# A change to a kernel

A Trainium2 kernel in raw Bass. Each change is traced through the code before it is run; then its result is given, and at the end why.

## The inputs

From the reference program:

~~~python
kernel_name = 'mk_perceiver_d2_seqx_r2_81bd69'
~~~

The reference program's inputs, by name, type and shape:

~~~text
x: float32 [4, 128, 512]
ctx_1024: float32 [4, 2048, 512]
mask_BxS2_bk0: bool [4, 2048]
L0_xattn_Wq: float32 [512, 512]
L0_xattn_bq: float32 [512]
L0_xattn_Wk: float32 [512, 512]
L0_xattn_bk: float32 [512]
L0_xattn_Wv: float32 [512, 512]
L0_xattn_bv: float32 [512]
L0_xattn_Wo: float32 [512, 512]
L0_xattn_bo: float32 [512]
L0_attn_mask: bool [1024, 1024]
L0_attn_Wq: float32 [512, 512]
L0_attn_bq: float32 [512]
L0_attn_Wk: float32 [512, 512]
L0_attn_bk: float32 [512]
L0_attn_Wv: float32 [512, 512]
L0_attn_bv: float32 [512]
L0_attn_Wo: float32 [512, 512]
L0_attn_bo: float32 [512]
L0_ffn_clip_x: float32 [1]
L0_ffn_clip_down: float32 [1]
L0_ffn_w_gate: float32 [1408, 512]
L0_ffn_w_up: float32 [1408, 512]
L0_ffn_w_down: float32 [512, 1408]
L1_xattn_ln_x_g: float32 [512]
L1_xattn_ln_x_b: float32 [512]
L1_xattn_ln_l_g: float32 [512]
L1_xattn_ln_l_b: float32 [512]
L1_xattn_Wq: float32 [512, 1024]
L1_xattn_Wkv: float32 [512, 2048]
L1_xattn_Wout: float32 [1024, 512]
L1_xattn_ln_o_g: float32 [512]
L1_xattn_ln_o_b: float32 [512]
L1_attn_W_qkv: float32 [1536, 512]
L1_attn_b_qkv: float32 [1536]
L1_ffn_w1: float32 [512, 2048]
L1_ffn_b1: float32 [2048]
L1_ffn_w2: float32 [2048, 512]
L1_ffn_b2: float32 [512]
~~~

## The kernel

This version passes the check below. Parts that the changes do not touch are left out, as marked.

~~~python
from contextlib import ExitStack
import concourse.bass as bass
from concourse import mybir
P = 128
B = 4
D = 512
KT = D // P
SKV = 2048
CH = 512
NCH = B * SKV // CH
H = 16
F0 = 1408
# ... lines 13 to 15 left out
BANK = 512
EPS = 1e-5
X_SCALE = 16.0
W_SCALE = 64.0
UNSCALE = 1.0 / (X_SCALE * W_SCALE)
# ... lines 21 to 25 left out
F16 = mybir.dt.float16
# ... lines 27 to 33 left out
def at_least(c, n):
    return c >= n if isinstance(c, int) else True
def before_last(c, n):
    return c + n < NCH if isinstance(c, int) else True
def batch_of(c):
    return c // (SKV // CH)
# ... lines 40 to 42 left out
    def sb(self, name, shape, dt=F32):
        return self.ctx.enter_context(self.nc.sbuf_tensor(f"{self.prefix}_{name}", shape, dt))
    def sem(self, name):
        SPENT.append(self.nc.alloc_semaphore(f"{self.prefix}_{name}"))
        return SPENT[-1]
# ... lines 48 to 52 left out
def layer_norm(nc, g, name, src, z, zT=None, affine=None, loads=()):
    with ExitStack() as ctx:
# ... lines 55 to 60 left out
        with nc.Block() as block:
            @block.sync
            def _(sp):
                load(sp, loads)
# ... lines 65 to 89 left out
            def _(act):
                act.wait_ge(var_done, 1)
                nc.scalar.activation(std[:], veps[:], ACT.Sqrt).then_inc(std_done, 1)
                if zT is not None:
                    for k in (0, 1):
# ... lines 95 to 97 left out
                        else:
                            nc.scalar.activation(zT[:, k, :], g.PS[:, k, :], ACT.Identity,
                                                 bias=affine[1][:, k:k + 1], scale=affine[0][:, k:k + 1])\
# ... lines 101 to 112 left out
    for dst, src, sem in loads:
        sp.dma_start(dst, src).then_inc(sem, 16)
def transpose_rows(nc, g, name, src, dst, tiles):
    with ExitStack() as ctx:
        m = Memory(nc, ctx, name)
        turned, copied_a, copied_v = m.sem("turned"), m.sem("copied_a"), m.sem("copied_v")
        with nc.Block() as block:
            @block.tensor
            def _(pe):
                for k in range(tiles):
                    for b in range(B):
                        t = nc.tensor.transpose(g.PS[:, k, b * P:(b + 1) * P],
                                                src[:, b, k * P:(k + 1) * P], g.ident[:])
                    t.then_inc(turned, 1)
            @block.scalar
            def _(act):
                for k in range(0, tiles, 2):
                    act.wait_ge(turned, k + 1)
                    nc.scalar.copy(dst[:, k, :], g.PS[:, k, :]).then_inc(copied_a, 1)
            @block.vector
            def _(dve):
                for k in range(1, tiles, 2):
                    dve.wait_ge(turned, k + 1)
                    nc.vector.tensor_copy(dst[:, k, :], g.PS[:, k, :]).then_inc(copied_v, 1)
def add_product(nc, g, name, a, w, bias, loaded):
    with ExitStack() as ctx:
# ... lines 139 to 142 left out
        with nc.Block() as block:
            @block.tensor
            def _(pe):
# ... lines 146 to 150 left out
                pe.wait_ge(loaded, 32)
# ... lines 152 to 159 left out
            def _(act):
                for k in (0, 2):
                    act.wait_ge(turned, k + 1)
                    nc.scalar.copy(aT[:, k, :], g.PS[:, k, :]).then_inc(copied_a, 1)
            @block.vector
            def _(dve):
# ... lines 166 to 168 left out
                dve.wait_ge(loaded, 32)
                for b in range(B):
                    nc.vector.tensor_tensor(g.x[:, b, :], g.x[:, b, :], bias[:], ALU.add).then_inc(based, 1)
# ... lines 172 to 174 left out
                    nc.vector.tensor_tensor(g.x[:, b, :], g.PS[:, 4 + b, :], g.x[:, b, :], ALU.add)\
                        .then_inc(added, 1)
def context_attention_0(nc, g, d):
# ... lines 178 to 213 stand in the diff
                    pe.wait_ge(loaded, 48)
                    for f in range(KT):
                        for k in range(KT):
# ... lines 217 to 222 stand in the diff
                        act.wait_ge(w_in[i], 16)
                        nc.scalar.activation(hi[:], w_raw[:, i, :], ACT.Copy, scale=W_SCALE).then_inc(w_hi_done, 1)
                    act.wait_ge(scaled, 1)
                    for f in range(KT):
# ... lines 227 to 239 stand in the diff
                    nc.vector.tensor_scalar(bqs[:], bq[:], DH ** -0.5, None, ALU.mult).then_inc(scaled, 1)
                    for i, (hi, lo) in enumerate(((wk_hi, wk_lo), (wv_hi, wv_lo))):
                        dve.wait_ge(w_hi_done, i + 1)
# ... lines 243 to 449 stand in the diff
                        for i, j in ((0, 0), (0, 1), (1, 0)):
                            for k in range(KT):
                                x = (c_hi, c_lo)[j][e]
                                if n < 4:
                                    mm = nc.tensor.matmul(out, wk[i][:, k, n * P:(n + 1) * P], x[:, k, :],
                                                          start=(step == 0), stop=(step == 11))
                                else:
                                    t = n - 4
                                    mm = nc.tensor.matmul(out, x[:, k, t * P:(t + 1) * P], wv[i][:, k, :],
# ... lines 459 to 484 stand in the diff
                                mm = nc.tensor.matmul(out, p[:, u % 4, h * P:(h + 1) * P],
                                                      v[e][:, t, 8 * half + h, :],
                                                      start=(u < 2 and h == 0 and step == 0),
                                                      stop=(u >= 6 and h == 7 and step == 2),
# ... lines 489 to 509 stand in the diff
            wo, bo, out_loaded = s.sb("wo", [P, KT, D]), s.sb("bo", [P, D]), s.sem("out_loaded")
            rec, bv = s.sb("rec", [P, B, H]), s.sb("bv", [P, D])
            loaded, rec_done, mul_done, a_done = s.sem("loaded"), s.sem("rec_done"), s.sem("mul_done"), s.sem("a_done")
            with nc.Block() as block:
                @block.sync
                def _(sp):
                    load(sp, [(bv[:], d["L0x_bv"].broadcast_to([P, D]), loaded),
                              (wo[:].rearrange("p k n -> p (k n)"), d["L0x_woT"], out_loaded),
                              (bo[:], d["L0x_bo"].broadcast_to([P, D]), out_loaded)])
                @block.vector
                def _(dve):
                    nc.vector.reciprocal(rec[:], acc[:, :, :, W - 1]).then_inc(rec_done, 1)
# ... lines 522 to 526 left out
                    dve.wait_ge(loaded, 16)
# ... lines 528 to 531 left out
def linear_attention_0(nc, g, d):
    DH, HG, W = D // H, 4, 33
    with ExitStack() as ctx:
# ... lines 535 to 538 left out
        with ExitStack() as sub:
# ... lines 540 to 542 left out
            bias, bv = s.sb("bias", [P, 2, KT]), s.sb("bv", [P, D])
            ex, pos = s.sb("ex", [P, 2 * KT, D]), s.sb("pos", [P, 2 * KT, D])
            w_in = [s.sem(f"w_in{i}") for i in range(3)]
            product, neg_done, exp_done, pos_done, phi_done = s.sem("product"), s.sem("neg_done"), s.sem("exp_done"), s.sem("pos_done"), s.sem("phi_done")
            cleared, v_done = s.sem("cleared"), s.sem("v_done")
# ... lines 548 to 555 left out
                def _(sp):
                    load(sp, [(g.gate_raw[:], d["w_gate"], g.gate_in)])
                @block.gpsimd
                def _(pool):
                    nc.gpsimd.memset(q[:], 0.0).then_inc(cleared, 1)
                    nc.gpsimd.memset(v[:, :, :, W - 1:W], 1.0).then_inc(cleared, 1)
# ... lines 562 to 578 left out
                def _(act):
                    for n in range(2 * KT):
                        act.wait_ge(neg_done, n + 1)
                        nc.scalar.activation(ex[:, n, :], ex[:, n, :], ACT.Exp).then_inc(exp_done, 1)
# ... lines 583 to 617 left out
        with ExitStack() as sub:
# ... lines 619 to 621 left out
            tri_in, scores, masked = s.sem("tri_in"), s.sem("scores"), s.sem("masked")
            outputs, den_done, rec_done, a_done = s.sem("outputs"), s.sem("den_done"), s.sem("rec_done"), s.sem("a_done")
# ... lines 624 to 627 left out
                def _(sp):
                    load(sp, [(tri[:], d["tri"], tri_in),
                              (wo[:].rearrange("p k n -> p (k n)"), d["L0a_woT"], out_loaded),
                              (bo[:], d["L0a_bo"].broadcast_to([P, D]), out_loaded)])
# ... lines 632 to 693 left out
        before = {"w_gate": 0, "w_up": FT0, "w_down": 2 * FT0}
        with nc.Block() as block:
            @block.sync
            def _(sp):
                sp.wait_ge(int_done, before["w_up"])
                sp.dma_start(raw[0][:], d["w_down"]).then_inc(loaded[0], 16)
                load(sp, loads)
# ... lines 701 to 763 left out
        scaled, w_hi_done, w_lo_done = m.sem("scaled"), m.sem("w_hi_done"), m.sem("w_lo_done")
# ... lines 765 to 780 left out
        clip_in, clip_exp, step, top_done, all_done = m.sem("clip_in"), m.sem("clip_exp"), m.sem("step"), m.sem("top_done"), m.sem("all_done")
        zq_done, turned, copied_a, copied_v = m.sem("zq_done"), m.sem("turned"), m.sem("copied_a"), m.sem("copied_v")
        gates, ups, sil_done, h_done, hmax_done = m.sem("gates"), m.sem("ups"), m.sem("sil_done"), m.sem("h_done"), m.sem("hmax_done")
        ones_set, diag_done, spread, spread_out = m.sem("ones_set"), m.sem("diag_done"), m.sem("spread"), m.sem("spread_out")
# ... lines 785 to 789 left out
            def _(sp):
                sp.dma_start(clip[:, 0:1], d["clip_x"].broadcast_to([P, 1])).then_inc(clip_in, 16)
                sp.dma_start(clip[:, 1:2], d["clip_down"].broadcast_to([P, 1])).then_inc(clip_in, 16)
# ... lines 793 to 921 left out
def context_attention_1(nc, g, d):
    HF, DH, W = 2, 64, 65
    FT = H // HF
    NT = CH // P
    UNITS = 16
    GQ = 4
    RING, S0, O0 = 3, 3, 5
# ... lines 929 to 942 left out
        q_hi, q_lo = m_.sb("q_hi", [P, B, FT, HF * P], F16), m_.sb("q_lo", [P, B, FT, HF * P], F16)
        acc, top = m_.sb("acc", [P, B, H, W]), m_.sb("top", [P, B, H])
# ... lines 945 to 957 left out
                loaded, made = s2.sem("loaded"), s2.sem("made")
# ... lines 959 to 976 left out
            qf = s.sb("qf", [P, FT, D])
            product, q_done = s.sem("product"), s.sem("q_done")
            cleared, hi_done, lo_done, x_hi_done, x_lo_done = (s.sem("cleared"), s.sem("hi_done"), s.sem("lo_done"),
                                                              s.sem("x_hi_done"), s.sem("x_lo_done"))
            with nc.Block() as block:
                @block.gpsimd
                def _(pool):
                    nc.gpsimd.memset(q_hi[:], 0.0).then_inc(cleared, 1)
                    nc.gpsimd.memset(q_lo[:], 0.0).then_inc(cleared, 1)
                    nc.gpsimd.tensor_scalar(x_hi[1][:], lT[:], X_SCALE, 0.0, ALU.mult, ALU.add).then_inc(x_hi_done, 1)
# ... lines 987 to 1040 left out
            cf = s.sb("cf", [P, NT, D])
# ... lines 1042 to 1049 left out
            p_hi, p_lo = s.sb("p_hi", [P, 4, BANK], F16), s.sb("p_lo", [P, 4, BANK], F16)
# ... lines 1051 to 1076 left out
            loaded, mask_in = s.sem("loaded"), [s.sem("mask_in0"), s.sem("mask_in1")]
            with ExitStack() as sub2:
                s2 = Memory(nc, sub2, "a1s")
                k_product, k_hi_done, k_lo_done = s2.sem("k_product"), s2.sem("k_hi_done"), s2.sem("k_lo_done")
                v_product, v_hi_done, v_lo_done = s2.sem("v_product"), s2.sem("v_hi_done"), s2.sem("v_lo_done")
                ones_set, plain, ctop_done, topb_done, top_done = (s2.sem("ones_set"), s2.sem("plain"), s2.sem("ctop_done"),
                                                                   s2.sem("topb_done"), s2.sem("top_done"))
                diag_done, scores, exp_done = s2.sem("diag_done"), s2.sem("scores"), s2.sem("exp_done")
                p_hi_done, p_lo_done, outputs, acc_done = (s2.sem("p_hi_done"), s2.sem("p_lo_done"), s2.sem("outputs"),
                                                          s2.sem("acc_done"))
                with nc.Block() as block:
                    @block.sync
                    def _(sp):
                        load(sp, [(cf[:].rearrange("p t n -> p (t n)"), d["ctx"][0], loaded),
                                  (mask8[0][:], d["maskrow"][0].broadcast_to([P, CH]), mask_in[0])])
# ... lines 1092 to 1218 left out
            k_product, k_hi_done, k_lo_done = s.sem("k_product"), s.sem("k_hi_done"), s.sem("k_lo_done")
# ... lines 1220 to 1223 left out
            scores, exp_done, p_hi_done, p_lo_done = s.sem("scores"), s.sem("exp_done"), s.sem("p_hi_done"), s.sem("p_lo_done")
            outputs, scaled, acc_done, passed = s.sem("outputs"), s.sem("scaled"), s.sem("acc_done"), s.sem("passed")
# ... lines 1226 to 1255 left out
                    def gate():
                        pool.sem_inc(passed, 1)
# ... lines 1258 to 1393 left out
                    def context_lo(c, e, k):
                        dve.wait_ge(x_hi_done, 4 * c + k + 1)
                        nc.vector.tensor_tensor(x_lo[e][:, k, :], xf[:, k % 2, :], x_hi[e][:, k, :], ALU.subtract)\
                            .then_inc(x_lo_done, 1)
# ... lines 1398 to 1445 left out
                    def p_low(c, v):
                        dve.wait_ge(p_hi_done, UNITS * c + v + 1)
                        nc.vector.tensor_tensor(p_lo[:, v % 4, :], pf[:, v % 2, :], p_hi[:, v % 4, :], ALU.subtract)\
                            .then_inc(p_lo_done, 1)
# ... lines 1450 to 1603 left out
                def _(sp):
                    sp.dma_start(w[:].rearrange("p k n -> p (k n)"), d["L1x_wo"]).then_inc(w_in, 16)
                    sp.dma_start(go[:], d["L1x_go"].broadcast_to([P, D])).then_inc(w_in, 16)
                    sp.dma_start(bo[:], d["L1x_bo"].broadcast_to([P, D])).then_inc(w_in, 16)
# ... lines 1608 to 1626 left out
                def _(dve):
                    dve.wait_ge(w_in, 48)
                    for b in range(B):
                        nc.vector.tensor_tensor(g.x[:, b, :], g.x[:, b, :], bo[:], ALU.add).then_inc(base_done, 1)
                @block.scalar
                def _(act):
                    for b in range(B):
                        act.wait_ge(product, b + 1)
                        nc.scalar.copy(o[:, b, :], g.PS[:, b, :]).then_inc(o_done, 1)
# ... lines 1636 to 1644 left out
def self_attention_1(nc, g, d):
    DH, HG, W = D // H, 4, 33
# ... lines 1647 to 1719 left out
                def _(act):
                    for f in range(KT):
                        act.wait_ge(turned, f + 1)
                        nc.scalar.activation(qT[:, f, :], g.PS[:, f, :], ACT.Copy, scale=DH ** -0.5).then_inc(q_out, 1)
# ... lines 1724 to 1751 left out
            scores, top_done, less_done, exp_done = (s.sem(n) for n in ("scores", "top_done", "less_done", "exp_done"))
# ... lines 1753 to 1829 left out
def fixed_point_ffn_1(nc, g, d):
    ONE = 256.0
    with ExitStack() as ctx:
# ... lines 1833 to 1852 left out
        outputs, o_done, or_done, x_done = m.sem("outputs"), m.sem("o_done"), m.sem("or_done"), m.sem("x_done")
        with nc.Block() as block:
# ... lines 1855 to 1880 left out
            def _(act):
                act.wait_ge(based, 3)
                def first(f):
# ... lines 1884 to 1886 left out
                    nc.scalar.activation(u[:, f % R, :], g.PS[:, f % 4, :], ACT.Identity, bias=b1s[:, f:f + 1],
                                         scale=ONE).then_inc(u_done, 1)
# ... lines 1889 to 1957 left out
def program(nc, d, out):
    SPENT.clear()
    with ExitStack() as ctx:
# ... lines 1961 to 1963 left out
        g.PS = ctx.enter_context(nc.psum_tensor("PS", [P, 8, BANK], F32))
        loaded, made = m.sem("loaded"), m.sem("made")
        with nc.Block() as block:
            @block.sync
            def _(sp):
                sp.dma_start(g.x[:], d["x"].rearrange("b p n -> p b n")).then_inc(loaded, 16)
                sp.dma_start(g.ident[:], d["ident"]).then_inc(loaded, 16)
                sp.wait_ge(loaded, 32)
            @block.vector
            def _(dve):
                dve.wait_ge(loaded, 32)
                nc.vector.tensor_copy(g.identb[:], g.ident[:]).then_inc(made, 1)
                dve.wait_ge(made, 1)
# ... lines 1977 to 1999 left out
            def _(sp):
                sp.dma_start(out.rearrange("b p n -> p b n"), g.x[:]).then_inc(stored, 16)
                sp.wait_ge(stored, 16)
def laid_out(inputs):
    import numpy as np
    a = {k: np.asarray(v) for k, v in inputs.items()}
    def rows(w):
        k = w.shape[0] // P
        return np.ascontiguousarray(w.reshape(k, P, -1).transpose(1, 0, 2).reshape(P, -1))
    def column(v):
# ... lines 2010 to 2015 stand in the diff
    freqs = (1.0 / np.float32(10000.0) ** (np.arange(0, 32, 2, dtype=np.float32) / np.float32(32))).astype(np.float32)
    ang = i.astype(np.float32)[:, None] * freqs[None, :]
    d = {
# ... lines 2019 to 2023 left out
        "ctxT": np.ascontiguousarray(ctx.reshape(NCH, CH, KT, P).transpose(0, 3, 2, 1).reshape(NCH, P, KT * CH)),
        "ctx": np.ascontiguousarray(ctx.reshape(NCH, CH // P, P, D).transpose(0, 2, 1, 3).reshape(NCH, P, KT * CH)),
        "maskrow": np.ascontiguousarray(a["mask_BxS2_bk0"].reshape(NCH, 1, CH)),
# ... lines 2027 to 2033 stand in the diff
        "L0a_bq": column(a["L0_attn_bq"]), "L0a_bk": column(a["L0_attn_bk"]),
        "L0a_bv": row(a["L0_attn_bv"]), "L0a_bo": row(a["L0_attn_bo"]),
# ... lines 2036 to 2061 left out
~~~

## The check

Each version is built for the chip and then run in the instruction-level simulator with its race detector on. The run must end, and the outputs must be finite and agree with the reference within bounds. A version can fail by a data race, a semaphore race, a deadlock, NaN or inf, wrong values, a read of memory that it has not written, or a refusal by the build. The simulator fills memory that was never written with NaN and refuses most reads of bytes that still belong to an earlier tile. The race detector takes semaphore waits and drains, with what follows from them, as order. Queue order serves between TensorE's matmuls and transposes, except in the row-tile case below; on another engine it does not order a compute instruction's write after an earlier compute instruction's read, whatever the distance. It also counts as data races, when nothing orders them, two engines on one PSUM bank and 32-partition quadrant, reads included; two matmuls from different row tiles of one tiling mode into one bank and quadrant; and two Pool instructions in which different Q7 cores both read or both write the same 16 partitions, the cores being counted from each operand's start partition. A wait on an engine's compute instruction covers its earlier compute instructions. Most reads of SBUF or PSUM bytes last written under another tensor's name are refused, padding included.

## Change 1, to the kernel above

~~~diff
--- before.py
+++ after.py
@@ -178,36 +178,60 @@
     DH, HG, W = D // H, 4, 33
     UNITS = 8
     S0, J0, O0 = 0, 4, 6
+    ROWS = 3 * DH + 2
+    COPIES = 3 * HG
+    MIN_ON_DVE = (2, 6)
+    LOW_ON_POOL = (3, 7)
     with ExitStack() as ctx:
         m = Memory(nc, ctx, "a0")
-        q_hi, q_lo = m.sb("q_hi", [P, B, KT, HG * P], F16), m.sb("q_lo", [P, B, KT, HG * P], F16)
+        qs = m.sb("qs", [P, HG, KT, D], F16)
         acc = m.sb("acc", [P, B, H, W])
         wk_hi, wk_lo = m.sb("wk_hi", [P, KT * D], F16), m.sb("wk_lo", [P, KT * D], F16)
         wv_hi, wv_lo = m.sb("wv_hi", [P, KT * D], F16), m.sb("wv_lo", [P, KT * D], F16)
-        bk = m.sb("bk", [P, KT])
         wk = [w[:].rearrange("p (k n) -> p k n", k=KT) for w in (wk_hi, wk_lo)]
         wv = [w[:].rearrange("p (k n) -> p k n", k=KT) for w in (wv_hi, wv_lo)]
         cf = [m.sb(f"cf{i}", [P, KT * CH]) for i in range(2)]
         loaded_c = [m.sem("loaded_c0"), m.sem("loaded_c1")]
+        qs_in = m.sem("qs_in")
         with ExitStack() as sub:
             s = Memory(nc, sub, "a0q")
             z, zT = s.sb("z", [P, B, D]), s.sb("zT", [P, KT, D])
             wq, bq, qf = s.sb("wq", [P, KT, D]), s.sb("bq", [P, KT]), s.sb("qf", [P, KT, D])
-            bqs = s.sb("bqs", [P, KT])
+            q_hi, q_lo = s.sb("q_hi", [P, KT, D], F16), s.sb("q_lo", [P, KT, D], F16)
+            bqs, bkm = s.sb("bqs", [P, KT]), s.sb("bkm", [P, KT, HG])
+            cq = s.sb("cq", [HG, KT, D])
+            cq_hi, cq_lo = s.sb("cq_hi", [HG, KT, D], F16), s.sb("cq_lo", [HG, KT, D], F16)
             loaded, product, q_done = s.sem("loaded"), s.sem("product"), s.sem("q_done")
             w_raw, w_in = s.sb("w_raw", [P, 2, KT * D]), [s.sem("w_in0"), s.sem("w_in1")]
             w_hi_done, w_lo_done = s.sem("w_hi_done"), s.sem("w_lo_done")
             layer_norm(nc, g, "a0ln", g.x, z, zT,
                        loads=[(wq[:].rearrange("p k n -> p (k n)"), d["L0x_wqT"], loaded),
-                              (bq[:], d["L0x_bq"], loaded), (bk[:], d["L0x_bk"], loaded)]
+                              (bq[:], d["L0x_bq"], loaded), (bkm[:], d["L0x_bkm"], loaded)]
                        + [(w_raw[:, 0, :], d["L0x_wkT"], w_in[0]), (w_raw[:, 1, :], d["L0x_wvT"], w_in[1])]
                        + [(cf[e][:], d["ctxT"][e], loaded_c[e]) for e in range(2)])
-            cleared, hi_done, lo_done, scaled = s.sem("cleared"), s.sem("hi_done"), s.sem("lo_done"), s.sem("scaled")
+            hi_done, lo_done, scaled = s.sem("hi_done"), s.sem("lo_done"), s.sem("scaled")
+            key_bias, cq_done, cq_hi_done, cq_lo_done = (s.sem("key_bias"), s.sem("cq_done"), s.sem("cq_hi_done"),
+                                                         s.sem("cq_lo_done"))
+            cleared = s.sem("cleared")
             with nc.Block() as block:
+                @block.sync
+                def _(sp):
+                    sp.wait_ge(hi_done, KT)
+                    for j in range(HG):
+                        r = slice(j * DH, (j + 1) * DH)
+                        sp.dma_start(qs[0:DH, j, :, :], q_hi[r, :, :]).then_inc(qs_in, 16)
+                        sp.dma_start(qs[2 * DH:3 * DH, j, :, :], q_hi[r, :, :]).then_inc(qs_in, 16)
+                    sp.wait_ge(lo_done, KT)
+                    for j in range(HG):
+                        sp.dma_start(qs[DH:2 * DH, j, :, :], q_lo[j * DH:(j + 1) * DH, :, :]).then_inc(qs_in, 16)
+                    sp.wait_ge(cq_hi_done, 1)
+                    sp.wait_ge(cq_lo_done, 1)
+                    for j in range(HG):
+                        sp.dma_start(qs[3 * DH:3 * DH + 1, j, :, :], cq_hi[j:j + 1, :, :]).then_inc(qs_in, 16)
+                        sp.dma_start(qs[3 * DH + 1:ROWS, j, :, :], cq_lo[j:j + 1, :, :]).then_inc(qs_in, 16)
+                    sp.wait_ge(qs_in, 16 * 5 * HG)
                 @block.gpsimd
                 def _(pool):
-                    nc.gpsimd.memset(q_hi[:], 0.0).then_inc(cleared, 1)
-                    nc.gpsimd.memset(q_lo[:], 0.0).then_inc(cleared, 1)
                     nc.gpsimd.memset(acc[:], 0.0).then_inc(cleared, 1)
                 @block.tensor
                 def _(pe):
@@ -217,6 +241,10 @@
                             mm = nc.tensor.matmul(g.PS[:, f, :], wq[:, k, f * P:(f + 1) * P], zT[:, k, :],
                                                   start=(k == 0), stop=(k == KT - 1))
                         mm.then_inc(product, 1)
+                    for f in range(KT):
+                        pe.wait_ge(q_done, f + 1)
+                        nc.tensor.matmul(g.PS[0:HG, 4 + f, :], bkm[:, f, :], qf[:, f, :], start=True, stop=True)\
+                            .then_inc(key_bias, 1)
                 @block.scalar
                 def _(act):
                     for i, hi in enumerate((wk_hi, wv_hi)):
@@ -227,13 +255,10 @@
                         act.wait_ge(product, f + 1)
                         nc.scalar.activation(qf[:, f, :], g.PS[:, f, :], ACT.Identity, bias=bqs[:, f:f + 1],
                                              scale=DH ** -0.5).then_inc(q_done, 1)
-                    act.wait_ge(cleared, 2)
-                    act.wait_ge(q_done, KT)
-                    for f in range(KT):
-                        for h in range(HG):
-                            r = slice(h * DH, (h + 1) * DH)
-                            nc.scalar.copy(q_hi[r, :, f, h * P:(h + 1) * P],
-                                           qf[r, f, :].rearrange("p (b n) -> p b n", b=B)).then_inc(hi_done, 1)
+                        act.wait_ge(q_done, f + 1)
+                        nc.scalar.copy(q_hi[:, f, :], qf[:, f, :]).then_inc(hi_done, 1)
+                    act.wait_ge(cq_done, 1)
+                    nc.scalar.copy(cq_hi[:], cq[:]).then_inc(cq_hi_done, 1)
                 @block.vector
                 def _(dve):
                     dve.wait_ge(loaded, 48)
@@ -243,207 +268,229 @@
                         nc.vector.scalar_tensor_tensor(out=lo[:], in0=w_raw[:, i, :], scalar=W_SCALE, in1=hi[:],
                                                        op0=ALU.mult, op1=ALU.subtract).then_inc(w_lo_done, 1)
                     for f in range(KT):
-                        for h in range(HG):
-                            r = slice(h * DH, (h + 1) * DH)
-                            dve.wait_ge(hi_done, f * HG + h + 1)
-                            nc.vector.tensor_tensor(q_lo[r, :, f, h * P:(h + 1) * P],
-                                                    qf[r, f, :].rearrange("p (b n) -> p b n", b=B),
-                                                    q_hi[r, :, f, h * P:(h + 1) * P], ALU.subtract)\
-                                .then_inc(lo_done, 1)
+                        dve.wait_ge(hi_done, f + 1)
+                        nc.vector.tensor_tensor(q_lo[:, f, :], qf[:, f, :], q_hi[:, f, :], ALU.subtract)\
+                            .then_inc(lo_done, 1)
+                    dve.wait_ge(key_bias, KT)
+                    nc.vector.tensor_scalar(cq[:], g.PS[0:HG, 4:8, :], 1.0, None, ALU.add).then_inc(cq_done, 1)
+                    dve.wait_ge(cq_hi_done, 1)
+                    nc.vector.tensor_tensor(cq_lo[:], cq[:], cq_hi[:], ALU.subtract).then_inc(cq_lo_done, 1)
         with ExitStack() as sub:
             s = Memory(nc, sub, "a0c")
             c_hi = [s.sb(f"c_hi{i}", [P, KT, CH], F16) for i in range(2)]
             c_lo = [s.sb(f"c_lo{i}", [P, KT, CH], F16) for i in range(2)]
-            kf = s.sb("kf", [P, KT, CH])
-            k_hi = [s.sb(f"k_hi{i}", [P, KT, CH], F16) for i in range(2)]
-            k_lo = [s.sb(f"k_lo{i}", [P, KT, CH], F16) for i in range(2)]
+            k_hi, k_lo = s.sb("k_hi", [P, KT, CH], F16), s.sb("k_lo", [P, KT, CH], F16)
+            ks = [s.sb(f"ks{i}", [P, HG, KT, CH], F16) for i in range(2)]
             v_hi = [s.sb(f"v_hi{i}", [P, CH // P, H, W], F16) for i in range(2)]
             v_lo = [s.sb(f"v_lo{i}", [P, CH // P, H, W], F16) for i in range(2)]
             r = s.sb("r", [P, 4, 2 * BANK])
             p_hi, p_lo = s.sb("p_hi", [P, 4, 2 * BANK], F16), s.sb("p_lo", [P, 4, 2 * BANK], F16)
             ones_set, c_hi_done, c_lo_done = s.sem("ones_set"), s.sem("c_hi_done"), s.sem("c_lo_done")
             k_product, v_product = s.sem("k_product"), s.sem("v_product")
-            kf_done, k_hi_done, k_lo_done = s.sem("kf_done"), s.sem("k_hi_done"), s.sem("k_lo_done")
+            k_hi_done, k_lo_done, ks_in = s.sem("k_hi_done"), s.sem("k_lo_done"), [s.sem("ks_in0"), s.sem("ks_in1")]
             v_hi_done, v_lo_done = s.sem("v_hi_done"), s.sem("v_lo_done")
             scores, neg_done, ln_done, exp_done = s.sem("scores"), s.sem("neg_done"), s.sem("ln_done"), s.sem("exp_done")
-            p_done, p_hi_done, p_lo_done = s.sem("p_done"), s.sem("p_hi_done"), s.sem("p_lo_done")
-            outputs, acc_done, passed = s.sem("outputs"), s.sem("acc_done"), s.sem("passed")
-            def whole(chunk, eng):
-                chunk(0, 0)
-                chunk(1, 1)
-                with eng.Fori(1, NCH // 2 - 1) as i:
-                    chunk(i * 2, 0)
-                    chunk(i * 2 + 1, 1)
-                chunk(NCH - 2, 0)
-                chunk(NCH - 1, 1)
+            min_done, p_done, p_hi_done = s.sem("min_done"), s.sem("p_done"), s.sem("p_hi_done")
+            low_v, low_p = s.sem("low_v"), s.sem("low_p")
+            outputs, acc_done = s.sem("outputs"), s.sem("acc_done")
+            ON_ACT = [u for u in range(UNITS) if u not in MIN_ON_DVE]
+            LOW_ON_DVE = [u for u in range(UNITS) if u not in LOW_ON_POOL]
+            def place(c, u, units):
+                return len(units) * c + len([x for x in units if x <= u])
+            def low_wait(eng, c, u):
+                if u in LOW_ON_POOL:
+                    eng.wait_ge(low_p, place(c, u, LOW_ON_POOL))
+                else:
+                    eng.wait_ge(low_v, place(c, u, LOW_ON_DVE))
+            def before(c, u, n):
+                i = UNITS * c + u - n
+                return (i // UNITS, i % UNITS) if i >= 0 else None
             def bank_pair(u):
                 s0 = S0 + 2 * (u % 2)
                 return g.PS[:, s0:s0 + 2, :].rearrange("p a n -> p (a n)")
             with nc.Block() as block:
                 @block.sync
                 def _(sp):
-                    def load_context(c, e):
-                        if not at_least(c, 2):
-                            return
-                        sp.wait_ge(c_lo_done, KT * (c - 1))
-                        sp.dma_start(cf[e][:], d["ctxT"][c] if isinstance(c, int)
-                                     else d["ctxT"][bass.ds(c, 1)].rearrange("a p n -> (a p) n"))\
-                            .then_inc(loaded_c[e], 16)
-                    whole(load_context, sp)
+                    def stack_keys(c):
+                        e = c % 2
+                        if c >= 2:
+                            sp.wait_ge(scores, UNITS * (c - 1))
+                        sp.wait_ge(k_hi_done, KT * (c + 1))
+                        for j in range(HG):
+                            rows = slice(j * DH, (j + 1) * DH)
+                            sp.dma_start(ks[e][0:DH, j, :, :], k_hi[rows, :, :]).then_inc(ks_in[e], 16)
+                            sp.dma_start(ks[e][DH:2 * DH, j, :, :], k_hi[rows, :, :]).then_inc(ks_in[e], 16)
+                        sp.wait_ge(k_lo_done, KT * (c + 1))
+                        for j in range(HG):
+                            sp.dma_start(ks[e][2 * DH:3 * DH, j, :, :], k_lo[j * DH:(j + 1) * DH, :, :])\
+                                .then_inc(ks_in[e], 16)
+                    stack_keys(0)
+                    for c in range(1, NCH):
+                        if c + 1 < NCH:
+                            sp.wait_ge(c_lo_done, KT * c)
+                            sp.dma_start(cf[(c + 1) % 2][:], d["ctxT"][c + 1]).then_inc(loaded_c[(c + 1) % 2], 16)
+                        stack_keys(c)
                 @block.gpsimd
                 def _(pool):
-                    def gate():
-                        pool.sem_inc(passed, 1)
-                    def context_hi(c, e, k):
+                    def context_hi(c, k):
+                        e = c % 2
                         pool.wait_ge(loaded_c[e], 16 * (c // 2 + 1))
-                        if at_least(c, 2):
+                        if c >= 2:
                             pool.wait_ge(v_product, 4 * (c - 1))
-                        gate()
                         nc.gpsimd.tensor_scalar(c_hi[e][:, k, :], cf[e][:, k * CH:(k + 1) * CH], X_SCALE, 0.0,
                                                 ALU.mult, ALU.add).then_inc(c_hi_done, 1)
-                    def key_hi(c, e, f):
-                        pool.wait_ge(kf_done, 4 * c + f + 1)
-                        if at_least(c, 2):
-                            pool.wait_ge(scores, UNITS * (c - 1))
-                        gate()
-                        nc.gpsimd.tensor_scalar(k_hi[e][:, f, :], kf[:, f, :], 1.0, 0.0, ALU.mult, ALU.add)\
-                            .then_inc(k_hi_done, 1)
+                    def p_high(c, u):
+                        pool.wait_ge(p_done, UNITS * c + u + 1)
+                        if before(c, u, 4):
+                            pool.wait_ge(outputs, UNITS * c + u - 3)
+                        nc.gpsimd.tensor_scalar(p_hi[:, u % 4, :], r[:, u % 4, :], 1.0, 0.0, ALU.mult, ALU.add)\
+                            .then_inc(p_hi_done, 1)
+                    def p_low(c, u):
+                        pool.wait_ge(p_hi_done, UNITS * c + u + 1)
+                        nc.gpsimd.tensor_tensor(p_lo[:, u % 4, :], r[:, u % 4, :], p_hi[:, u % 4, :], ALU.subtract)\
+                            .then_inc(low_p, 1)
+                    for k in range(KT):
+                        context_hi(0, k)
                     for e in range(2):
                         nc.gpsimd.memset(v_hi[e][:, :, :, W - 1:W], 1.0).then_inc(ones_set, 1)
                         nc.gpsimd.memset(v_lo[e][:, :, :, W - 1:W], 0.0).then_inc(ones_set, 1)
+                    pool.wait_ge(ones_set, 4)
+                    for e in range(2):
+                        nc.gpsimd.memset(ks[e][3 * DH:ROWS, :, :, :], 1.0).then_inc(ones_set, 1)
+                    pool.wait_ge(ones_set, 6)
                     for k in range(KT):
-                        context_hi(0, 0, k)
-                    for f in range(KT):
-                        key_hi(0, 0, f)
-                    for k in range(KT):
-                        context_hi(1, 1, k)
-                    def chunk(c, e):
+                        context_hi(1, k)
+                    for c in range(NCH):
                         for u in range(UNITS):
-                            if before_last(c, 1) and 1 <= u <= KT:
-                                key_hi(c + 1, 1 - e, u - 1)
-                            pool.wait_ge(p_done, UNITS * c + u + 1)
-                            if at_least(c, 1) or u >= 4:
-                                pool.wait_ge(outputs, UNITS * c + u - 3)
-                            gate()
-                            nc.gpsimd.tensor_scalar(p_hi[:, u % 4, :], r[:, u % 4, :], 1.0, 0.0, ALU.mult, ALU.add)\
-                                .then_inc(p_hi_done, 1)
-                            if before_last(c, 2) and 3 <= u < KT + 3:
-                                context_hi(c + 2, e, u - 3)
-                    whole(chunk, pool)
+                            p_high(c, u)
+                            if u in LOW_ON_POOL:
+                                p_low(c, u)
+                            if c + 2 < NCH and 4 <= u < KT + 4:
+                                context_hi(c + 2, u - 4)
                 @block.scalar
                 def _(act):
-                    def key_f32(c, e, f):
-                        act.wait_ge(k_product, 4 * c + f + 1)
-                        if at_least(c, 1):
-                            act.wait_ge(k_hi_done, 4 * (c - 1) + f + 1)
-                            act.wait_ge(k_lo_done, 4 * (c - 1) + f + 1)
-                        nc.scalar.activation(kf[:, f, :], g.PS[:, J0 + f % 2, :], ACT.Identity,
-                                             bias=bk[:, f:f + 1], scale=UNSCALE).then_inc(kf_done, 1)
-                    def value_hi(c, e, t):
+                    def key_hi(c, f):
+                        act.wait_ge(k_product, KT * c + f + 1)
+                        if c >= 1:
+                            act.wait_ge(ks_in[(c - 1) % 2], 16 * COPIES * ((c - 1) // 2 + 1))
+                        nc.scalar.activation(k_hi[:, f, :], g.PS[:, J0 + f % 2, :], ACT.Copy, scale=UNSCALE)\
+                            .then_inc(k_hi_done, 1)
+                    def value_hi(c, t):
                         act.wait_ge(v_product, 4 * c + t + 1)
-                        if at_least(c, 2):
+                        if c >= 2:
                             act.wait_ge(outputs, UNITS * (c - 1))
-                        nc.scalar.activation(v_hi[e][:, t, :, 0:DH], g.PS[:, J0 + t % 2, :], ACT.Copy,
+                        nc.scalar.activation(v_hi[c % 2][:, t, :, 0:DH], g.PS[:, J0 + t % 2, :], ACT.Copy,
                                              scale=UNSCALE).then_inc(v_hi_done, 1)
-                    def evacuate(c, e, n):
-                        key_f32(c, e, n) if n < 4 else value_hi(c, e, n - 4)
+                    def evacuate(c, n):
+                        key_hi(c, n) if n < 4 else value_hi(c, n - 4)
+                    def below_zero(c, u):
+                        if before(c, u, 4):
+                            low_wait(act, *before(c, u, 4))
+                        if u in MIN_ON_DVE:
+                            act.wait_ge(min_done, place(c, u, MIN_ON_DVE))
+                            nc.scalar.activation(r[:, u % 4, :], r[:, u % 4, :], ACT.Ln, scale=-1.0, bias=1.0)\
+                                .then_inc(ln_done, 1)
+                        else:
+                            act.wait_ge(scores, UNITS * c + u + 1)
+                            nc.scalar.activation(r[:, u % 4, :], bank_pair(u), ACT.Relu, scale=-1.0, bias=1.0)\
+                                .then_inc(neg_done, 1)
+                            act.wait_ge(neg_done, place(c, u, ON_ACT))
+                            nc.scalar.activation(r[:, u % 4, :], r[:, u % 4, :], ACT.Ln, bias=1.0)\
+                                .then_inc(ln_done, 1)
+                        act.wait_ge(ln_done, UNITS * c + u + 1)
+                        nc.scalar.activation(r[:, u % 4, :], r[:, u % 4, :], ACT.Exp, scale=-1.0)\
+                            .then_inc(exp_done, 1)
                     nc.scalar.preload_act_table_set(LN_EXP_SET)
                     for n in range(8):
-                        evacuate(0, 0, n)
-                    def chunk(c, e):
+                        evacuate(0, n)
+                    for c in range(NCH):
                         for u in range(UNITS):
-                            if before_last(c, 1) and u >= 1:
-                                evacuate(c + 1, 1 - e, u - 1)
-                            act.wait_ge(scores, UNITS * c + u + 1)
-                            if at_least(c, 1) or u >= 4:
-                                act.wait_ge(p_lo_done, UNITS * c + u - 3)
-                            nc.scalar.activation(r[:, u % 4, :], bank_pair(u), ACT.Relu, scale=-1.0)\
-                                .then_inc(neg_done, 1)
-                            act.wait_ge(neg_done, UNITS * c + u + 1)
-                            nc.scalar.activation(r[:, u % 4, :], r[:, u % 4, :], ACT.Ln, bias=1.0)\
-                                .then_inc(ln_done, 1)
-                            act.wait_ge(ln_done, UNITS * c + u + 1)
-                            nc.scalar.activation(r[:, u % 4, :], r[:, u % 4, :], ACT.Exp, scale=-1.0)\
-                                .then_inc(exp_done, 1)
-                        if before_last(c, 1):
-                            evacuate(c + 1, 1 - e, UNITS - 1)
-                    whole(chunk, act)
+                            if c + 1 < NCH and u >= 1:
+                                evacuate(c + 1, u - 1)
+                            below_zero(c, u)
+                        if c + 1 < NCH:
+                            evacuate(c + 1, UNITS - 1)
                 @block.vector
                 def _(dve):
-                    def context_lo(c, e, k):
+                    def context_lo(c, k):
+                        e = c % 2
                         dve.wait_ge(c_hi_done, KT * c + k + 1)
                         nc.vector.scalar_tensor_tensor(out=c_lo[e][:, k, :], in0=cf[e][:, k * CH:(k + 1) * CH],
                                                        scalar=X_SCALE, in1=c_hi[e][:, k, :],
                                                        op0=ALU.mult, op1=ALU.subtract).then_inc(c_lo_done, 1)
-                    def split_lo(c, e, n):
+                    def split_lo(c, n):
                         if n < 4:
                             dve.wait_ge(k_hi_done, 4 * c + n + 1)
-                            nc.vector.tensor_tensor(k_lo[e][:, n, :], kf[:, n, :], k_hi[e][:, n, :], ALU.subtract)\
-                                .then_inc(k_lo_done, 1)
+                            nc.vector.scalar_tensor_tensor(out=k_lo[:, n, :], in0=g.PS[:, J0 + n % 2, :],
+                                                           scalar=UNSCALE, in1=k_hi[:, n, :], op0=ALU.mult,
+                                                           op1=ALU.subtract).then_inc(k_lo_done, 1)
                         else:
                             t = n - 4
                             dve.wait_ge(v_hi_done, 4 * c + t + 1)
                             nc.vector.scalar_tensor_tensor(
-                                out=v_lo[e][:, t, :, 0:DH],
+                                out=v_lo[c % 2][:, t, :, 0:DH],
                                 in0=g.PS[:, J0 + t % 2, :].rearrange("p (h n) -> p h n", h=H), scalar=UNSCALE,
-                                in1=v_hi[e][:, t, :, 0:DH], op0=ALU.mult, op1=ALU.subtract).then_inc(v_lo_done, 1)
-                    def add_positive(c, u):
+                                in1=v_hi[c % 2][:, t, :, 0:DH], op0=ALU.mult, op1=ALU.subtract).then_inc(v_lo_done, 1)
+                    def below_zero(c, u):
+                        if u in MIN_ON_DVE:
+                            dve.wait_ge(scores, UNITS * c + u + 1)
+                            if before(c, u, 4):
+                                low_wait(dve, *before(c, u, 4))
+                            nc.vector.tensor_scalar(r[:, u % 4, :], bank_pair(u), -1.0, 0.0, ALU.add, ALU.min)\
+                                .then_inc(min_done, 1)
+                    def larger(c, u):
                         dve.wait_ge(exp_done, UNITS * c + u + 1)
-                        nc.vector.scalar_tensor_tensor(out=r[:, u % 4, :], in0=bank_pair(u), scalar=0.0,
-                                                       in1=r[:, u % 4, :], op0=ALU.max, op1=ALU.add)\
+                        nc.vector.tensor_tensor(r[:, u % 4, :], bank_pair(u), r[:, u % 4, :], ALU.max)\
                             .then_inc(p_done, 1)
                     def p_low(c, u):
+                        if u in LOW_ON_POOL:
+                            return
                         dve.wait_ge(p_hi_done, UNITS * c + u + 1)
                         nc.vector.tensor_tensor(p_lo[:, u % 4, :], r[:, u % 4, :], p_hi[:, u % 4, :], ALU.subtract)\
-                            .then_inc(p_lo_done, 1)
+                            .then_inc(low_v, 1)
                     def accumulate(c):
                         for half in range(2):
                             dve.wait_ge(outputs, UNITS * c + 7 + half)
-                            a = acc[:, bass.ds(batch_of(c), 1), 8 * half:8 * half + 8, :]\
-                                .rearrange("p a h n -> p (a h n)")
+                            a = acc[:, c // 4, 8 * half:8 * half + 8, :].rearrange("p h n -> p (h n)")
                             nc.vector.tensor_tensor(a, g.PS[:, O0 + half, 0:8 * W], a, ALU.add)\
                                 .then_inc(acc_done, 1)
                     for k in range(KT):
-                        context_lo(0, 0, k)
+                        context_lo(0, k)
                     for n in range(8):
-                        split_lo(0, 0, n)
+                        split_lo(0, n)
                     for k in range(KT):
-                        context_lo(1, 1, k)
-                    def chunk(c, e):
+                        context_lo(1, k)
+                    for c in range(NCH):
                         for u in range(UNITS):
-                            if u >= 1:
-                                add_positive(c, u - 1)
-                            elif at_least(c, 1):
-                                add_positive(c - 1, UNITS - 1)
-                            if before_last(c, 1) and u >= 1:
-                                split_lo(c + 1, 1 - e, u - 1)
-                            if u >= 2:
-                                p_low(c, u - 2)
-                            elif at_least(c, 1):
-                                p_low(c - 1, UNITS - 2 + u)
-                            if u == 2 and at_least(c, 1):
+                            below_zero(c, u)
+                            if before(c, u, 1):
+                                larger(*before(c, u, 1))
+                            if c + 1 < NCH and u >= 1:
+                                split_lo(c + 1, u - 1)
+                            if before(c, u, 2):
+                                p_low(*before(c, u, 2))
+                            if u == 2 and c >= 1:
                                 accumulate(c - 1)
-                            if before_last(c, 2) and u >= 4:
-                                context_lo(c + 2, e, u - 4)
-                        if before_last(c, 1):
-                            split_lo(c + 1, 1 - e, UNITS - 1)
-                    whole(chunk, dve)
-                    add_positive(NCH - 1, UNITS - 1)
+                            if c + 2 < NCH and u >= 4:
+                                context_lo(c + 2, u - 4)
+                        if c + 1 < NCH:
+                            split_lo(c + 1, UNITS - 1)
+                    larger(NCH - 1, UNITS - 1)
                     p_low(NCH - 1, UNITS - 2)
                     p_low(NCH - 1, UNITS - 1)
                     accumulate(NCH - 1)
                 @block.tensor
                 def _(pe):
-                    def project(c, e, n):
+                    def project(c, n):
+                        e = c % 2
                         if n == 0:
                             pe.wait_ge(c_lo_done, KT * (c + 1))
-                        if n == 0 and at_least(c, 1):
-                            pe.wait_ge(v_lo_done, 4 * c - 1)
-                        if n == 1 and at_least(c, 1):
-                            pe.wait_ge(v_lo_done, 4 * c)
-                        if 2 <= n <= 5:
-                            pe.wait_ge(kf_done, 4 * c + n - 1)
-                        if n >= 6:
+                        if n < 2:
+                            if c >= 1:
+                                pe.wait_ge(v_lo_done, 4 * c - 1 + n)
+                        elif n < 6:
+                            pe.wait_ge(k_lo_done, 4 * c + n - 1)
+                        else:
                             pe.wait_ge(v_lo_done, 4 * c + n - 5)
                         out = g.PS[:, J0 + n % 2, :]
                         step = 0
@@ -459,26 +506,26 @@
                                                           start=(step == 0), stop=(step == 11))
                                 step += 1
                         mm.then_inc(k_product if n < 4 else v_product, 1)
-                    def score(c, e, u):
+                    def score(c, u):
+                        e, b = c % 2, c // 4
                         if u == 0:
-                            pe.wait_ge(k_lo_done, 4 * c + 4)
-                        if at_least(c, 1) or u >= 2:
+                            pe.wait_ge(ks_in[e], 16 * COPIES * (c // 2 + 1))
+                        if before(c, u, 2):
                             pe.wait_ge(p_done, UNITS * c + u - 1)
                         t, half = u // 2, u % 2
-                        for f in (2 * half, 2 * half + 1):
-                            out = g.PS[:, S0 + 2 * (u % 2) + f % 2, :]
-                            for step, (k, q) in enumerate(((k_hi, q_hi), (k_hi, q_lo), (k_lo, q_hi))):
-                                qb = q[:, bass.ds(batch_of(c), 1), f, :].rearrange("p a n -> p (a n)")
-                                mm = nc.tensor.matmul(out, k[e][:, f, t * P:(t + 1) * P], qb,
-                                                      start=(step == 0), stop=(step == 2))
+                        for i in range(8):
+                            f, j = 2 * half + i // HG, i % HG
+                            mm = nc.tensor.matmul(g.PS[:, S0 + 2 * (u % 2) + i // HG, j * P:(j + 1) * P],
+                                                  ks[e][0:ROWS, j, f, t * P:(t + 1) * P],
+                                                  qs[0:ROWS, j, f, b * P:(b + 1) * P], start=True, stop=True)
                         mm.then_inc(scores, 1)
-                    def output(c, e, u):
-                        t, half = u // 2, u % 2
+                    def output(c, u):
+                        e, t, half = c % 2, u // 2, u % 2
                         if u == 0:
                             pe.wait_ge(v_lo_done, 4 * c + 4)
-                        if u < 2 and at_least(c, 1):
+                        if u < 2 and c >= 1:
                             pe.wait_ge(acc_done, 2 * (c - 1) + half + 1)
-                        pe.wait_ge(p_lo_done, UNITS * c + u + 1)
+                        low_wait(pe, c, u)
                         for h in range(8):
                             out = g.PS[:, O0 + half, h * W:(h + 1) * W]
                             for step, (p, v) in enumerate(((p_hi, v_hi), (p_lo, v_hi), (p_hi, v_lo))):
@@ -489,21 +536,18 @@
                                                       skip_group_check=True)
                         mm.then_inc(outputs, 1)
                     LAG = 3
-                    pe.wait_ge(ones_set, 4)
+                    pe.wait_ge(ones_set, 6)
                     for n in range(8):
-                        project(0, 0, n)
-                    def chunk(c, e):
+                        project(0, n)
+                    for c in range(NCH):
                         for u in range(UNITS):
-                            score(c, e, u)
-                            if before_last(c, 1):
-                                project(c + 1, 1 - e, u)
-                            if u >= LAG:
-                                output(c, e, u - LAG)
-                            elif at_least(c, 1):
-                                output(c - 1, 1 - e, UNITS - LAG + u)
-                    whole(chunk, pe)
+                            score(c, u)
+                            if c + 1 < NCH:
+                                project(c + 1, u)
+                            if before(c, u, LAG):
+                                output(*before(c, u, LAG))
                     for u in range(UNITS - LAG, UNITS):
-                        output(NCH - 1, 1, u)
+                        output(NCH - 1, u)
         with ExitStack() as sub:
             s = Memory(nc, sub, "a0o")
             a = s.sb("a", [P, B, D])
@@ -2010,6 +2054,12 @@
         return np.ascontiguousarray(v.reshape(-1, P).T)
     def row(v):
         return np.ascontiguousarray(v.reshape(1, -1))
+    def masked_column(v):
+        m = np.zeros((P, KT, H // KT), v.dtype)
+        for j in range(H // KT):
+            rows = slice(j * (D // H), (j + 1) * (D // H))
+            m[rows, :, j] = v.reshape(KT, P).T[rows]
+        return m
     ctx = a["ctx_1024"]
     i = np.arange(P)
     half = 16
@@ -2027,7 +2077,7 @@
         "maskcol": np.ascontiguousarray(a["mask_BxS2_bk0"].reshape(NCH * CH // P, P).T),
         "L0x_wqT": rows(a["L0_xattn_Wq"].T), "L0x_wkT": rows(a["L0_xattn_Wk"].T),
         "L0x_wvT": rows(a["L0_xattn_Wv"].T), "L0x_woT": rows(a["L0_xattn_Wo"].T),
-        "L0x_bq": column(a["L0_xattn_bq"]), "L0x_bk": column(a["L0_xattn_bk"]),
+        "L0x_bq": column(a["L0_xattn_bq"]), "L0x_bkm": masked_column(a["L0_xattn_bk"]),
         "L0x_bv": row(a["L0_xattn_bv"]), "L0x_bo": row(a["L0_xattn_bo"]),
         "L0a_wqT": rows(a["L0_attn_Wq"].T), "L0a_wkT": rows(a["L0_attn_Wk"].T),
         "L0a_wvT": rows(a["L0_attn_Wv"].T), "L0a_woT": rows(a["L0_attn_Wo"].T),
~~~

### Trace

1. The diff, hunk by hunk.
 - Setup: `q_hi`/`q_lo` [P,B,KT,512] become `qs` [P,HG,KT,D] F16; `bk` goes and `bkm` arrives; `cq`, `cq_hi`, `cq_lo` sit on 4 partitions; semaphores `qs_in`, `key_bias`, `cq_*` are new.
 - Query block: SP issues 20 DMAs into `qs`; PE adds four matmuls into PSUM banks 4 to 7, partitions 0:4; ACT and DVE make hi/lo splits of q and cq.
 - Main block: `kf` goes, `k_hi`/`k_lo` are single, `ks[0..1]` is stacked by 12 DMAs a chunk on `ks_in[e]`; `Fori` becomes a Python loop over 16 chunks; `passed` and its gate go.
 - `r` is made by ACT or, for units 2 and 6, by DVE; the low parts of units 3 and 7 move to Pool; `p_lo_done` splits into `low_v` and `low_p`.
 - Pool's `context_hi` moves from `3 <= u < KT + 3` to `4 <= u < KT + 4`, index `u - 4`.
 - Scores become one K=98 matmul per head. `masked_column` lays out the key bias.

2. Does the new algebra hold? With s the score, row 96/97 adds bias + 1, so PSUM holds s+1. ACT computes relu(-(s+1)+1) = relu(-s), then 1/(1+relu(-s)). DVE's path gives min(s,0), then `scale=-1.0, bias=1.0` gives 1-min(s,0), which is 1+|s| for s<0. `ALU.max` with s+1 returns s+1 for s>0 and 1/(1+|s|) for s<0, equal to the old sum. Rows pair as `ks` hi,hi,lo against `qs` hi,lo,hi. The values agree.

3. Query block order. `wait_ge(qs_in, 16 * 5 * HG)` = 320 matches 8+4+8 = 20 DMAs. Each DMA follows `hi_done`, `lo_done` or the cq waits. The key-bias matmuls wait `q_done` f+1 and use banks 4 to 7, while ACT reads banks 0 to 3. DVE reads `g.PS[0:HG, 4:8, :]` after `key_bias` 4. Removed waits `cleared` 2 guarded memsets of q that no longer exist. This closes.

4. Are the Pool memsets at partition 96 ordered against those from partition 0? The cores are counted from the start partition, so core 0 and core 6 meet there. `pool.wait_ge(ones_set, 4)` precedes and `pool.wait_ge(ones_set, 6)` follows. Ordered.

5. Key stacking. `key_hi(c, f)` overwrites `k_hi` after `ks_in[(c-1)%2]` reaches 192*((c-1)//2+1); for c=1 that is 192 on `ks_in0`, all 12 copies of chunk 0, including those that follow `k_lo_done`. The next increments on that semaphore, chunk 2, need `k_hi_done` 12, which come after that wait. `ks[e]` is refilled only after `scores` 8(c-1). PE waits `ks_in[e]` 192*(c//2+1). No race and no mixed wait appears.

6. PSUM banks 4 and 5. `project(c, 2)` waits `k_lo_done` 4c+1, and that split waits `k_hi_done`, so both readers of n=0 are finished. `project(c, 0)` waits `v_lo_done` 4c-1, the third value of the prior chunk. Banks 0 to 3: `score` for unit i waits `p_done` i-1, the `larger` of unit i-2. Closed.

7. Ring `r`: unit 2 of chunk c on DVE waits the low part of (c-1, 6), done by DVE itself at u=0 through `p_low(*before(c, u, 2))`, which is earlier in its stream. Unit 6 waits unit 2's low, issued at u=4. No self-wait there.

8. Question: does the shifted `context_hi` still come in time for DVE's `context_lo`? Initial values: Pool runs `context_hi(0, k)` and `context_hi(1, k)`, so `c_hi_done` = 8 when the loops begin. Next is c=0.
 - Pool, u=0 to 3: `p_high(0, u)` only (with `p_low` at 3), no context work.
 - Pool, u=4: `p_high(0, 4)` first runs `pool.wait_ge(p_done, UNITS * c + u + 1)`, that is `p_done` >= 5. Only after it comes `context_hi(2, 0)`, the ninth increment of `c_hi_done`.
 - DVE, u=1 to 4: `larger(*before(c, u, 1))` runs units 0, 1, 2, 3, so `p_done` = 4 at u=4.
 - DVE, still u=4: `if c + 2 < NCH and u >= 4: context_lo(c + 2, u - 4)` calls `context_lo(2, 0)`, which runs `dve.wait_ge(c_hi_done, KT * c + k + 1)` = 4*2+0+1 = 9.
 - DVE's fifth `p_done` is `larger(0, 4)`, which stands at u=5, behind that wait in the same stream.

9. So Pool needs `p_done` 5 from DVE before giving `c_hi_done` 9, and DVE needs `c_hi_done` 9 before giving `p_done` 5. Does anything else raise either semaphore? `c_hi_done` is incremented only in Pool's `context_hi`, `p_done` only in DVE's `larger`; both definitions stand whole in the diff. The removed code had `context_hi(c + 2, e, u - 3)` at Pool's u=3, needing only `p_done` 4, which DVE's u=4 supplied before `context_lo`. The one-unit shift removed that slack while DVE's index stayed at `u - 4`.

10. Does an earlier wait stop this point being reached? DVE at u=2 waits `scores` 3; PE's `score(0, 2)` waits `p_done` 1, given at DVE's u=1. ACT at u=2 waits `min_done` 1, given by that DVE step. `split_lo(1, 0..3)` follow ACT's evacuations, whose projections PE has issued. `p_low(0, 2)` at DVE's u=4 needs `p_hi_done` 3, and Pool's first four units need no outputs. Every stream reaches c=0, u=4, then stops. PE and ACT drain their few remaining units and stall as well.

11. Remaining places. The DVE `scalar_tensor_tensor` for `k_lo` has one PSUM and one SBUF input, which is legal. Pool's `p_low` touches SBUF only and follows `p_hi_done`, after `outputs` freed the slot. Main-block space: `q` saves 16384 bytes a partition while `ks`, `k_hi`, `k_lo` against the old five buffers add 16384, so there is no growth.

12. Weighing: the cycle between DVE and Pool at chunk 0, unit 4 depends on no timing; it holds on every schedule. No race or illegal operand was found before it. The forecast is a deadlock.

Verdict before the run: it deadlocks (chance of passing: 2 in 100).

### Result

The version deadlocked.

~~~text
DeadlockException: Deadlock detected!
simulate(): machine quiescent with 47 timeline(s) still parked — deadlock:
  core 0 I-1267: parked on SemWait { wait: SyncWait { sync_type: semaphore, id: 142, ant_name: Some("a0c_min_done"), wait_mode: sem_ge_imm, wait_value: Some(2), wait_reg: None }, receive_overhead_ns: 8 }
  core 0 I-2456: parked on SemWait { wait: SyncWait { sync_type: semaphore, id: 128, ant_name: Some("a0c_c_hi_done"), wait_mode: sem_ge_imm, wait_value: Some(9), wait_reg: None }, receive_overhead_ns: 7 }
  core 0 I-323: parked on SemWait { wait: SyncWait { sync_type: semaphore, id: 138, ant_name: Some("a0c_scores"), wait_mode: sem_ge_imm, wait_value: Some(8), wait_reg: None }, receive_overhead_ns: 0 }
  core 0 I-3705: parked on SemWait { wait: SyncWait { sync_type: semaphore, id: 143, ant_name: Some("a0c_p_done"), wait_mode: sem_ge_imm, wait_value: Some(5), wait_reg: None }, receive_overhead_ns: 29 }
[cut]
~~~

## Trying a fix

Steps 8 and 9 found this: DVE is parked on `a0c_c_hi_done` 9, short of its fifth `p_done`. The printed `p_done` 5 fits Pool or PE. ACT's `min_done` 2 and SP's `scores` 8 follow; the list is cut. Pool must supply `context_hi` one unit earlier.

~~~diff
--- before.py
+++ after.py
@@ -366,6 +366,6 @@
                             if u in LOW_ON_POOL:
                                 p_low(c, u)
-                            if c + 2 < NCH and 4 <= u < KT + 4:
-                                context_hi(c + 2, u - 4)
+                            if c + 2 < NCH and 3 <= u < KT + 3:
+                                context_hi(c + 2, u - 3)
                 @block.scalar
                 def _(act):
~~~

At unit 3 Pool needs `p_done` 4, which DVE gives at u=4 ahead of `context_lo(2, 0)`; units 4 to 6 keep that lead. The early `context_hi` still waits for its load and `v_product`, both supplied before, so counts and buffers stay sound. No space is added. The remaining risk is a fault in later chunks, or a value outside the bounds, that the early deadlock hid; the waits followed through the loop show none. Chance of passing: 89 in 100.

The patched version passed the check.

The pass confirms that the cycle is gone and that it hid no second fault the check finds; the patched version was not run on a chip. It cures the fault, adds no order, and gives up only the later place of `context_hi`. "Pool must supply `context_hi` one unit earlier" is too strong: calling `context_hi(c + 2, u - 4)` ahead of `p_high(c, u)` in the same unit would, by the code, do too.

## Why change 1 failed

The rule comes from the code: an increment behind a wait in its own stream cannot satisfy that wait, neither directly nor by way of another engine that needs it first. Before the change, `context_hi(c + 2, e, u - 3)` stood one unit earlier in Pool's stream, and DVE had given all that this unit asks for before its own `context_lo`. A chip would hang as well; the Trainium skill's page on debugging hangs lists unsatisfiable semaphore waits as a cause. Not run on a chip.

The trace in hindsight. The forecast was right, and by the real cause: steps 8 and 9 decided it.

Step 10 is false in "Every stream reaches c=0, u=4, then stops". Pool and DVE stop there. ACT reaches unit 6, where it waits for `min_done` 2, as I-1267 shows; PE by the code goes on to `score(0, 6)`, which needs `p_done` 5; SP reaches `stack_keys(2)`, which needs `scores` 8. The step's own last sentence, about the units PE and ACT have left, partly mends this.

The result settles that the cycle is reached and that no earlier wait blocks it. The patched version settles, for the simulator, the closings of steps 2 to 7 and 11. No step named a second fault, and the run of the patched version showed none.

To carry over. When a change moves one engine's work to a later unit of a software pipeline, write out, for the units concerned and above all the first, the semaphore values that producer and consumer each need and give, in stream order, and check that the two never each wait for an increment that stands behind the other's wait.
